# A change to a kernel

A Trainium2 kernel in raw Bass for eight cores. Each change is traced through the code before it is run; then its result is given, and at the end why.

## The inputs

From the reference program:

~~~python
kernel_name = 'mk_seq_postln_d1_jaxref_1024_d92851'
def setup_inputs(seed: int = 0):
    np.random.seed(seed)
    _w = jnp.asarray
    def _L0_attn_setup():
        import jax, jax.numpy as jnp
        import numpy as np
        import math
        D_MODEL = 1024
        N_HEADS = 16
        D_K = D_MODEL // N_HEADS
        MAX_REL = 32
        key = jax.random.key(seed)
        ks = jax.random.split(key, 8)
        B, S = (8, 1024)
        x = jax.random.normal(ks[0], (B, S, D_MODEL), dtype=jnp.float32)
        scale = 1.0 / math.sqrt(D_MODEL)
        Wq = jax.random.normal(ks[1], (D_MODEL, D_MODEL), dtype=jnp.float32) * scale
        Wk = jax.random.normal(ks[2], (D_MODEL, D_MODEL), dtype=jnp.float32) * scale
        Wv = jax.random.normal(ks[3], (D_MODEL, D_MODEL), dtype=jnp.float32) * scale
        Wo = jax.random.normal(ks[4], (D_MODEL, D_MODEL), dtype=jnp.float32) * scale
        b_o = jnp.zeros((D_MODEL,), dtype=jnp.float32)
        rel_k_emb = jax.random.normal(ks[5], (2 * MAX_REL + 1, D_K), dtype=jnp.float32) * 0.02
        rel_v_emb = jax.random.normal(ks[6], (2 * MAX_REL + 1, D_K), dtype=jnp.float32) * 0.02
        return {'x': x, 'Wq': Wq, 'Wk': Wk, 'Wv': Wv, 'Wo': Wo, 'b_o': b_o, 'rel_k_emb': rel_k_emb, 'rel_v_emb': rel_v_emb}
    _L0_attn_in = _L0_attn_setup()
    def _L0_ffn_setup():
        import jax, jax.numpy as jnp
        import numpy as np
        B, S, D_MODEL, D_HIDDEN = (4, 2048, 1024, 4096)
        def act_quant(x):
            scale = 127.0 / jnp.clip(jnp.max(jnp.abs(x), axis=-1, keepdims=True), 1e-05)
            return jnp.clip(jnp.round(x * scale), -128, 127) / scale
        def weight_quant(w):
            scale = 1.0 / jnp.clip(jnp.mean(jnp.abs(w)), 1e-05)
            return jnp.clip(jnp.round(w * scale), -1, 1) / scale
        def bit_linear(x, w):
            xq = x + jax.lax.stop_gradient(act_quant(x) - x)
            wq = w + jax.lax.stop_gradient(weight_quant(w) - w)
            return jnp.einsum('bsd,hd->bsh', xq, wq)
        def depthwise_conv1d(x_bcl, w, b):
            y = jax.lax.conv_general_dilated(x_bcl, w, window_strides=(1,), padding=[(1, 1)], dimension_numbers=('NCH', 'OIH', 'NCH'), feature_group_count=x_bcl.shape[1])
            return y + b[None, :, None]
        key = jax.random.key(seed)
        ks = jax.random.split(key, 5)
        lim1 = 1.0 / np.sqrt(D_MODEL)
        lim2 = 1.0 / np.sqrt(D_HIDDEN)
        limc = 1.0 / np.sqrt(3.0)
        return {'x': jax.random.normal(ks[0], (B, S, D_MODEL), dtype=jnp.float32), 'w1': jax.random.uniform(ks[1], (D_HIDDEN, D_MODEL), jnp.float32, -lim1, lim1), 'conv_w': jax.random.uniform(ks[2], (D_HIDDEN, 1, 3), jnp.float32, -limc, limc), 'conv_b': jax.random.uniform(ks[3], (D_HIDDEN,), jnp.float32, -limc, limc), 'w2': jax.random.uniform(ks[4], (D_MODEL, D_HIDDEN), jnp.float32, -lim2, lim2)}
    _L0_ffn_in = _L0_ffn_setup()
    _d = {
        "L0_attn_x": _L0_attn_in["x"],
        "L0_attn_Wq": _L0_attn_in["Wq"],
        "L0_attn_Wk": _L0_attn_in["Wk"],
        "L0_attn_Wv": _L0_attn_in["Wv"],
        "L0_attn_Wo": _L0_attn_in["Wo"],
        "L0_attn_b_o": _L0_attn_in["b_o"],
        "L0_attn_rel_k_emb": _L0_attn_in["rel_k_emb"],
        "L0_attn_rel_v_emb": _L0_attn_in["rel_v_emb"],
        "L0_ffn_w1": _L0_ffn_in["w1"],
        "L0_ffn_conv_w": _L0_ffn_in["conv_w"],
        "L0_ffn_conv_b": _L0_ffn_in["conv_b"],
        "L0_ffn_w2": _L0_ffn_in["w2"],
    }
    _x0 = _d["L0_attn_x"]
    _d["L0_attn_x"] = jax.random.normal(jax.random.fold_in(jax.random.key(seed), 1), (8, 2048, 1024), dtype=_x0.dtype)
    del _x0
    return _d
~~~

## The kernel

This version passes the check below. Parts that the changes do not touch are left out, as marked.

~~~python
import numpy as np
import concourse.bass as bass
import concourse.mybir as mybir
from contextlib import ExitStack
from concourse.bass_utils import run_bass_kernel_spmd
F32 = mybir.dt.float32
BF16 = mybir.dt.bfloat16
FP8 = mybir.dt.float8e4
AF = mybir.ActivationFunctionType
ALU = mybir.AluOpType
AX = mybir.AxisListType.X
RND_C = 1.5 * 2 ** 23
LOW = -3.0e38
S, D, H, DH = 2048, 1024, 16, 4096
NT, KC, HC = S // 128, D // 128, DH // 128
# ... lines 16 to 21 stand in the diff
CPAD = 8 * CW + 96
LP = 320
USLOT = 4 * 128 * (LP + 1)
FSLOT = 8 * 128 * LP
SB_BYTES = 212832
F0_AT = 80
ABS_AT = 24
ABS_LATE = 12
WS_AT = 44
class Prog:
    def __init__(self):
        self.nc = bass.Bass("TRN2", target_bir_lowering=False)
# ... lines 34 to 37 left out
    def _dram(self):
        dt = self.nc.dram_tensor
        self.x_in = dt("x_in", [S, D], F32, kind="ExternalInput")
        self.xt_in = dt("xt_in", [D, S], F32, kind="ExternalInput")
# ... lines 42 to 52 left out
        self.out_d = dt("out", [S, D], F32, kind="ExternalOutput")
        self.f_d = dt("f_d", [1, 2 * FSLOT + 256], BF16)
        self.u_d = dt("u_d", [1, 4 * USLOT], BF16)
        self.w1q_d = dt("w1q_d", [128, KC * DH], FP8)
        self.w2q_d = dt("w2q_d", [128, HC * D], FP8)
        self.x1_d = dt("x1_d", [S, D], F32)
    def _sbuf(self):
# ... lines 60 to 63 left out
        def at(name, cols, dtype, alias=None, rows=128):
            n = (cols * mybir.dt.size(dtype) + 31) & ~31
            off = top[0] if alias is None else alias
            if alias is None:
                top[0] += n
            return nc.alloc_sbuf_tensor_at(name, [rows, cols], dtype, offset=off)
        o_kt, o_qt, o_vh, o_vl, o_a = (base + 32768 * i for i in range(5))
        o_w = o_a + 65536
        top[0] = o_w
        self.kt = at("kt", 8 * S, BF16, o_kt)
        self.qt = at("qt", 8 * S, BF16, o_qt)
        self.vh = at("vh", NT * D, BF16, o_vh)
        self.vl = at("vl", NT * D, BF16, o_vl)
        self.xt = at("xt", KC * S, BF16, o_a)
        self.wk = at("wk", KC * D, BF16, o_a + 32768)
        self.wv = at("wv", KC * D, BF16, o_a + 32768)
        self.wq = at("wq", KC * D, BF16, o_a + 49152)
        K = 1024
        self.pt = at("pt", NPT * 1024, BF16, o_a)
        self.pw = at("pw", 8 * WIN, BF16, o_a + 12 * K)
        self.ut = at("ut", 2 * 1024, BF16, o_a + 15 * K)
# ... lines 85 to 90 stand in the diff
        self.m8 = at("m8", 32, F32, o_a + 29 * K + 384)
        self.onesf = at("onesf", 128, F32, o_a + 29 * K + 512)
        self.xr = [at("xr%d" % i, D, F32, o) for i, o in enumerate(
            (o_w + 4 * K, o_w + 8 * K, o_a, o_a + 4 * K, o_a + 8 * K))]
        self.bob = at("bob", D, F32, o_w + 4 * K)
        self.bop = at("bop", 2 * D, BF16, o_w + 8 * K)
        self.bo3 = at("bo3", D, BF16, o_w)
        self.ones3 = at("ones3", 128, BF16, o_w + 2 * K)
        self.wo = at("wo", KC * D, BF16, o_a + 32 * K)
        self.qtmp = at("qtmp", 3 * D, F32, o_a + 12 * K)
        self.xq = at("xq", 2 * D, BF16, o_a + 24 * K)
        self.w1q = at("w1q", KC * DH, FP8, o_kt)
        self.xq2 = at("xq2", HC * 512, BF16, o_qt)
        self.xqt = at("xqt", KC * S, BF16, o_vh)
        self.h2 = at("h2", HC * 512, F32, o_a)
        self.w2s = at("w2s", 3 * 4096, FP8, o_vl)
        self.y = at("y", 4 * D, F32, o_vl + 12 * K)
        self.acc2 = at("acc2", 2 * 512, F32, o_vl + 28 * K)
        self.habs = at("habs", 2048, F32, o_w + 4 * K)
# ... lines 110 to 120 left out
        self.ident = at("ident", 128, BF16)
# ... lines 122 to 137 left out
    def _psum(self):
        nc = self.nc
        self.pss = [nc.alloc_psum_tensor("pss%d" % i, [128, 1024], F32) for i in range(3)]
        self.psc = nc.alloc_psum_tensor("psc", [128, 512], F32)
        self.psm = nc.alloc_psum_tensor("psm", [128, 512], F32)
    def bank(self, i):
        if i < 6:
            return self.pss[i // 2][:, (i % 2) * 512:(i % 2) * 512 + 512]
        return self.psc[:, :] if i == 6 else self.psm[:, :]
    def _count(self):
        self.ej, n = {}, 0
        for T in range(NSTEP):
            a, s = divmod(T, 16)
            b, u = divmod(T - LAG, 16)
            if a + 1 < NPAIR and s < 4:
                self.ej["F", a + 1, s] = n
                n += 1
            if 0 <= b < NPAIR:
                self.ej["S", b, u] = n
                n += 2
# ... lines 158 to 163 stand in the diff
            if T == WS_AT + 2:
                self.ej["ws", 0, 0] = n
                n += 1
    def rbank(self, j):
        return self.bank(j % 3)
    def ebank(self, j):
        return self.bank(3 + j % 3)
    def window(self, t):
        return (32 if t == 0 else 0), (160 if t == NT - 1 else WIN)
    def kinds(self, g, u):
        r = u - 4 * g
# ... lines 175 to 180 left out
    def sp_consts(self, e):
# ... lines 182 to 184 left out
        e.dma_start(out=self.rv64[:, :], in_=bass.AP(self.rv_in, 64 * 64, [[0, 128], [1, 64]])).then_inc(s["c_in"], 16)
        e.dma_start(out=self.rv0[:, :], in_=bass.AP(self.rv_in, 0, [[0, 128], [1, 64]])).then_inc(s["c_in"], 16)
# ... lines 187 to 189 left out
        for i in range(2):
            e.dma_start(out=bass.AP(self.f_d, i * FSLOT, [[LP, 1024], [1, LP]]),
                        in_=bass.AP(self.zrow, 0, [[320, 128], [0, 8], [1, LP]])).then_inc(s["z_out"], 16)
        e.dma_start(out=bass.AP(self.u_d, 0, [[USLOT // 32, 128], [320, 16], [1, 320]]),
                    in_=bass.AP(self.zrow, 0, [[320, 128], [0, 16], [1, 320]])).then_inc(s["z_out"], 16)
        e.dma_start(out=bass.AP(self.u_d, 16 * 320, [[USLOT // 32, 128], [1, 16]]),
                    in_=self.zrow[:, 0:16]).then_inc(s["z_out"], 16)
        e.dma_start(out=bass.AP(self.f_d, 2 * FSLOT, [[256, 1], [1, 256]]),
                    in_=self.zrow[0:1, 0:256]).then_inc(s["z_out"], 16)
    def dve_consts(self, e):
        s = self.sem
        e.memset(self.zrow[:, :], 0.0).then_inc(s["c_set"], 1)
        e.memset(self.ident[:, :], 1.0)
# ... lines 203 to 218 left out
        e.tensor_scalar(self.gk[:, 0:128], bass.AP(self.rkt, 0, [[65, 128], [0, 128]]),
# ... lines 220 to 224 left out
    def gp_consts(self, e):
        s = self.sem
        e.wait_ge(s["c_set"], 2)
        e.affine_select(self.ident[:, :], self.ident[:, :], [[-1, 128]],
# ... lines 229 to 231 left out
    def gp_load(self, e):
        s = self.sem
        def part(dst, src, i, sem):
            e.dma_start(out=dst[:, i * 2048:(i + 1) * 2048],
                        in_=bass.AP(src, i * 256 * D, [[D, 128], [128 * D, 2], [1, D]])).then_inc(s[sem], 16)
# ... lines 237 to 239 left out
        def columns(nb, i, sem):
            e.dma_start(out=bass.AP(self.xt, i * 4 * S + nb * 512, [[KC * S, 128], [S, 4], [1, 512]]),
                        in_=bass.AP(self.xt_in, i * 512 * S + nb * 512, [[S, 128], [128 * S, 4], [1, 512]])
# ... lines 243 to 257 left out
        for hp in range(2):
# ... lines 259 to 269 left out
    def pe_proj(self, e):
        s = self.sem
        for kc in range(KC):
            if kc % 2 == 0:
                e.wait_ge(s["wk_in%d" % (kc // 2)], 16)
            if kc % 4 == 0:
                e.wait_ge(s["x_in0" + "ab"[kc // 4]], 16)
            for p in range(8):
                m = e.matmul(self.bank(p), self.wk[:, kc * D + p * 128: kc * D + p * 128 + 128],
                             self.xt[:, kc * S: kc * S + 512], start=(kc == 0), stop=(kc == KC - 1))
                if kc == KC - 1:
                    m.then_inc(s["proj_ps"], 1)
        for i in range(8, 96):
# ... lines 283 to 291 left out
            if i < 64:
# ... lines 293 to 297 left out
                for kc in range(KC):
                    m = e.matmul(o, w[:, kc * D + p * 128: kc * D + p * 128 + 128],
                                 self.xt[:, kc * S + nb * 512: kc * S + nb * 512 + 512],
                                 start=(kc == 0), stop=(kc == KC - 1))
            else:
# ... lines 303 to 305 left out
                for kc in range(KC):
                    m = e.matmul(o, self.xt[:, kc * S + tt * 128: kc * S + tt * 128 + 128],
                                 self.wv[:, kc * D + hf * 512: kc * D + hf * 512 + 512],
                                 start=(kc == 0), stop=(kc == KC - 1))
# ... lines 310 to 330 left out
    def proj_dst(self, i):
        t, nb, p = (self.kt if i < 32 else self.qt), (i % 32) // 8, i % 8
        return t[:, p * S + nb * 512: p * S + nb * 512 + 512]
    def act_proj(self, e):
        s = self.sem
        for i in range(0, ABS_AT, 2):
            e.wait_ge(s["proj_ps"], i + 1)
            e.activation(self.proj_dst(i), self.bank(i % 8), AF.Copy,
                         scale=1.0 if i < 32 else 0.125).then_inc(s["proj_act"], 1)
        for i in range(64 - ABS_LATE):
            if 44 <= i < 48:
                k = i - 44
                e.wait_ge(s["f0_ps"], k + 1)
                e.activation(self.fbuf[:, 2 * k * WIN:2 * k * WIN + 2 * WIN],
                             self.bank((F0_AT + k) % 8)[:, 0:2 * WIN], AF.Copy).then_inc(s["f0"], 1)
# ... lines 346 to 360 left out
    def load_w(self, e, i, sem):
        o = self.wst[:, i % 3 * 1024: i % 3 * 1024 + 1024]
        if i < 32:
            kc, c = i // 4, i % 4 * 1024
            e.dma_start(out=o, in_=self.w1_in[kc * 128:(kc + 1) * 128, c:c + 1024]).then_inc(sem, 16)
# ... lines 366 to 368 left out
    def dve_proj(self, e):
# ... lines 370 to 382 left out
        for i in range(64, 96):
# ... lines 384 to 386 left out
            for dst, rv in ((self.vh, self.rv64), (self.vl, self.rv0)):
                v = e.tensor_add(dst[:, c:c + 512].rearrange("p (h d) -> p h d", d=64),
                                 self.bank((i + 4 if i >= F0_AT else i) % 8).rearrange("p (h d) -> p h d", d=64),
                                 bass.AP(rv, 0, [[64, 128], [0, 8], [1, 64]]))
            v.then_inc(s["proj_dve"], 1)
    def q0(self, pr):
        return (pr % 8) * S + (pr // 8) * 512
    def pe_rel(self, e, pr, i):
        s = self.sem
        j = self.ej["F", pr, i]
        if j >= 3:
            e.wait_ge(s["e_done"], j - 2)
        hs = slice(i // 2 * 64, i // 2 * 64 + 64)
        for k in range(2):
            q = self.q0(pr) + (i % 2 * 2 + k) * 128
            m = e.matmul(self.ebank(j)[:, k * WIN:(k + 1) * WIN], self.qt[hs, q:q + 128], self.gk[hs, :],
                         start=(k == 0), stop=(k == 1))
        m.then_inc(s["e_ps"], 1)
    def band_part(self, T):
        pr, st = divmod(T, 16)
        tl, c = divmod(st, 4)
# ... lines 408 to 410 left out
    def pe_first(self, e, T):
        s = self.sem
        pr, st = divmod(T, 16)
        tl, c = divmod(st, 4)
        t = (pr // 8) * 4 + tl
        a, b = self.band_part(T)
        for hp in range(2):
            j = 2 * T + hp
            if j >= 3:
                e.wait_ge(s["mx"], j - 2)
            hs = slice(hp * 64, hp * 64 + 64)
            p = (pr % 8) * S
            m = e.matmul(self.rbank(j), self.qt[hs, p + t * 128: p + t * 128 + 128],
                         self.kt[hs, p + c * 512: p + c * 512 + 512], start=True, stop=a >= b)
            if a >= b:
                m.then_inc(s["r_ps"], 1)
    def pe_first_band(self, e, T):
        s = self.sem
        pr, st = divmod(T, 16)
        tl, c = divmod(st, 4)
# ... lines 431 to 435 left out
        for hp in range(2):
            cb = 96 + (hp * 4 + tl) * CW + a - base
            e.matmul(self.rbank(2 * T + hp)[:, a - 512 * c: b - 512 * c], self.ident[:, :],
                     self.cb[pr % 3][:, cb: cb + b - a], start=False, stop=True).then_inc(s["r_ps"], 1)
    def near(self, pr, u):
        return [tl for tl in range(4) if abs(u - (pr // 8) * 4 - tl) <= 1]
    def pe_second(self, e, pr, u):
        s = self.sem
        g, p = pr // 8, (pr % 8) * S
        j = self.ej["S", pr, u]
        q = self.q0(pr)
        near = self.near(pr, u)
        for hp in range(2):
            if j + hp >= 3:
                e.wait_ge(s["e_done"], j + hp - 2)
            hs = slice(hp * 64, hp * 64 + 64)
            e.matmul(self.ebank(j + hp), self.kt[hs, p + u * 128: p + u * 128 + 128],
                     self.qt[hs, q:q + 512], start=True, stop=False)
        if u == 0:
            e.wait_ge(s["e_done"], self.ej["M", pr, 0] + 1)
        for kind, c0, c1 in self.kinds(g, u):
            for hp in range(2):
                r = slice(hp * 64, hp * 64 + 64)
                o = pr % 2 * 512
                m = e.matmul(self.ebank(j + hp)[:, c0:c1], self.sel[kind][r, :],
                             self.mrow[r, o + c0:o + c1], start=False, stop=(not near and c1 == 512))
                if not near and c1 == 512:
                    m.then_inc(s["e_ps"], 1)
    def pe_second_band(self, e, pr, u):
        s = self.sem
        j = self.ej["S", pr, u]
        near = self.near(pr, u)
        for hp in range(2):
            for tl in near:
                cb = (hp * 4 + tl) * CW + 128 * (u - (pr // 8) * 4 - tl + 1)
                m = e.matmul(self.ebank(j + hp)[:, tl * 128:tl * 128 + 128],
                             self.cb[pr % 3][:, cb:cb + 128], self.ident[:, :], start=False, stop=(tl == near[-1]))
            if near:
                m.then_inc(s["e_ps"], 1)
    def pe_window(self, e, pr, i):
        s = self.sem
        hp = i // 2
        j = self.ej["W", pr, i]
        hs = slice(hp * 64, hp * 64 + 64)
        e.wait_ge(s["e_done"], j - 2)
        for k in range(2):
# ... lines 482 to 484 left out
            q, kb = self.q0(pr) + tl * 128, (pr % 8) * S + 128 * t - 32
            e.matmul(self.ebank(j)[:, k * WIN + w0:k * WIN + w1], self.qt[hs, q:q + 128],
                     self.kt[hs, kb + w0:kb + w1], start=(k == 0), stop=False)
    def pe_window_band(self, e, pr, i):
        s = self.sem
        j = self.ej["W", pr, i]
        w = [self.window((pr // 8) * 4 + i % 2 * 2 + k) for k in range(2)]
        if w[0] == w[1]:
            m = e.matmul(self.ebank(j)[:, 0:2 * WIN].rearrange("p (a c) -> p a c", c=WIN), self.ident[:, :],
                         bass.AP(self.cb[pr % 3], 96 + 2 * i * CW, [[CPAD, 128], [CW, 2], [1, WIN]]),
                         start=False, stop=True)
        else:
            for k in range(2):
                cb = 96 + (2 * i + k) * CW
# ... lines 499 to 504 stand in the diff
        e.wait_ge(s["e_done"], j - 2)
        e.wait_ge(s["m"], 8 * (pr + 1))
        for tl in range(4):
            m = e.matmul(self.ebank(j)[:, tl * 128:tl * 128 + 128], self.mcol[:, tl * 128:tl * 128 + 128],
                         self.ident[:, :], start=True, stop=True)
        m.then_inc(s["e_ps"], 1)
    def pe_av(self, e, pr, u):
        s = self.sem
        e.wait_ge(s["e_done"], self.ej["S", pr, u] + 2)
        if u == 0 and pr:
            e.wait_ge(s["nrm"], pr)
            e.wait_ge(s["ln"], 2 * pr - 1)
        vb, pb = u * D + (pr % 8) * 128, (16 * pr + u) % NPT * 1024
        for kind, c0, c1 in self.kinds(pr // 8, u):
            v = self.vl if kind else self.vh
            for hp in range(2):
                e.matmul(self.psc[hp * 64:hp * 64 + 64, c0:c1], v[:, vb + hp * 64:vb + hp * 64 + 64],
                         self.pt[:, pb + hp * 512 + c0:pb + hp * 512 + c1], start=(u == 0 and c0 == 0), stop=False)
            for hp in range(2 if kind == 2 else 0):
                e.matmul(self.psc[hp * 64:hp * 64 + 64, c0:c1], self.dmix[:, :],
                         self.pt[:, pb + hp * 512 + c0:pb + hp * 512 + c1], start=False, stop=False)
        for hp in range(2):
            m = e.matmul(self.psm[hp * 64:hp * 64 + 64, :], self.onesb[:, 0:64],
                         self.pt[:, pb + hp * 512:pb + hp * 512 + 512], start=(u == 0), stop=(u == 15))
        m.then_inc(s["avs"], 1)
# ... lines 530 to 536 stand in the diff
                             self.ut[:, ub:ub + 512], start=False, stop=(blk == 1))
        m.then_inc(s["av"], 1)
    def pe_attention(self, e):
        s = self.sem
        e.wait_ge(s["proj_act"], ABS_AT // 2)
        e.wait_ge(s["proj_dve"], 96 - ABS_AT // 2)
        e.wait_ge(s["c_ready"], 1)
        e.wait_ge(s["c_ident"], 1)
        for T in range(NSTEP + 1):
            a, st = divmod(T, 16)
            b, u = divmod(T - LAG, 16)
            if a + 1 < NPAIR and st < 4:
                self.pe_rel(e, a + 1, st)
            if 0 <= b < NPAIR:
                self.pe_second(e, b, u)
            if a < NPAIR:
                self.pe_first(e, T)
            if 0 <= b < NPAIR and u < 4:
                self.pe_window(e, b, u)
            if 0 <= b < NPAIR:
                self.pe_second_band(e, b, u)
            if a < NPAIR:
# ... lines 559 to 564 stand in the diff
                j = self.ej["ws", 0, 0]
                e.wait_ge(s["e_done"], j - 2)
                e.wait_ge(s["w_sc"], 1)
                e.matmul(self.ebank(j)[:, 0:2], self.onesf[:, :], self.sw[:, 6:8],
                         start=True, stop=True).then_inc(s["e_ps"], 1)
            if u == 0 and b >= 1:
                self.pe_av(e, b - 1, 15)
                self.pe_band(e, b - 1)
            if 0 <= b < NPAIR and u >= 2:
                if u == 2:
                    self.pe_av(e, b, 0)
                self.pe_av(e, b, u - 1)
    def act_rel(self, e, pr, i):
        s = self.sem
        j = self.ej["F", pr, i]
        e.wait_ge(s["e_ps"], j + 1)
        if pr >= 2 and i == 0:
            if pr == 2:
                e.wait_ge(s["f0_out"], 32)
            else:
                e.wait_ge(s["f_out"], 32 * (pr - 2))
        o = ((pr % 2) * 8 + 2 * i) * WIN
        e.activation(self.fbuf[:, o:o + 2 * WIN], self.ebank(j)[:, 0:2 * WIN], AF.Copy).then_inc(s["e_done"], 1)
    def act_exp(self, e, pr, u, hp):
        s = self.sem
        j, n = self.ej["S", pr, u] + hp, 16 * pr + u
        e.wait_ge(s["e_ps"], j + 1)
        if n >= NPT:
            e.wait_ge(s["avs"], n - NPT + 1)
        o = n % NPT * 1024 + hp * 512
        e.activation(self.pt[:, o:o + 512], self.ebank(j), AF.Exp).then_inc(s["e_done"], 1)
    def act_window(self, e, pr, i):
        s = self.sem
        j, hp = self.ej["W", pr, i], i // 2
        e.wait_ge(s["e_ps"], j + 1)
        if i % 2 == 0:
            e.wait_ge(s["u_out%d" % hp], 16 * pr)
        for k in range(2):
            n = 2 * i + k
            w0, w1 = self.window((pr // 8) * 4 + n % 4)
# ... lines 605 to 610 stand in the diff
        e.wait_ge(s["e_ps"], j + 1)
        if pr >= 2:
            e.wait_ge(s["av"], pr - 1)
        o = pr % 2 * 512
        e.activation(self.mrow[:, o:o + 512], self.ebank(j), AF.Copy).then_inc(s["e_done"], 1)
    def act_ln(self, e, pr):
        s = self.sem
        e.wait_ge(s["avs"], 16 * pr + 16)
        if pr:
            e.wait_ge(s["nrm"], pr)
        e.activation(self.rec[:, :], self.psm[:, :], AF.Ln).then_inc(s["ln"], 1)
    def act_inv(self, e, pr):
        s = self.sem
        e.wait_ge(s["ln"], 2 * pr + 1)
        e.activation(self.rec[:, :], self.rec[:, :], AF.Exp, scale=-1.0).then_inc(s["ln"], 1)
    def act_attention(self, e):
        s = self.sem
        e.wait_ge(s["proj_dve"], 96 - ABS_AT // 2)
        for T in range(NSTEP + 2):
            a, st = divmod(T, 16)
            b, u = divmod(T - LAG, 16)
            if a + 1 < NPAIR and st < 4:
                self.act_rel(e, a + 1, st)
            if 4 <= T < 4 + ABS_LATE:
                self.act_abs_w(e, 60 - ABS_LATE + T)
            if T == LAG:
                e.wait_ge(s["a_set"], 1)
            if 0 <= b < NPAIR:
                self.act_exp(e, b, u, 0)
            if u == 1 and b >= 1:
                self.act_ln(e, b - 1)
            if 0 <= b < NPAIR:
                self.act_exp(e, b, u, 1)
            if u == 1 and b >= 1:
# ... lines 645 to 650 stand in the diff
                j = self.ej["ws", 0, 0]
                e.wait_ge(s["e_ps"], j + 1)
                e.activation(self.sw[:, 8:10], self.ebank(j)[:, 0:2], AF.Copy).then_inc(s["e_done"], 1)
    def mxcol(self, pr, hp, tl, c):
        return ((pr % 2 * 2 + hp) * 4 + tl) * 6 + c
    def dve_max(self, e, T, hp):
        s = self.sem
        pr, st = divmod(T, 16)
        tl, c = divmod(st, 4)
        g = pr // 8
        edge = 128 * (4 * g + tl) - 32
# ... lines 662 to 664 left out
        e.wait_ge(s["r_ps"], j + 1)
        k = min(max(edge - 512 * c, 0), 512)
        if k:
            r = e.reduce_max(self.mx[:, o + c:o + c + 1], b[:, 0:k], axis=AX)
        if k < 512:
            n = o + c + (2 if tl == 0 else 1) if k == 0 else o + g + 1
            r = e.reduce_max(self.mx[:, n:n + 1], b[:, k:512], axis=AX)
        r.then_inc(s["mx"], 1)
    def dve_rowmax(self, e, pr, part):
# ... lines 674 to 676 left out
        mx = self.mx[:, pr % 2 * 48:pr % 2 * 48 + 48].rearrange("p (t c) -> p t c", c=6)
        dl = bass.AP(self.cb[pr % 3], 96, [[CPAD, 128], [CW, 8]])
        def col(i):
            return bass.AP(self.mcol, i, [[512, 128], [64, 2], [128, 4]])
        if part == 0:
            e.wait_ge(s["mx"], 32 * (pr + 1))
# ... lines 683 to 686 left out
            e.reduce_max(far, mx[:, :, 0:g + 1], axis=AX).then_inc(s["m"], 1)
            e.reduce_max(near, mx[:, :, g + 1:6], axis=AX).then_inc(s["m"], 1)
        if part == 1:
            e.wait_ge(s["m"], k + 2)
            e.tensor_add(far, far, dl).then_inc(s["m"], 1)
            if pr:
                e.wait_ge(s["e_ps"], self.ej["M", pr - 1, 0] + 1)
# ... lines 694 to 696 left out
        if part == 2:
            e.wait_ge(s["m"], k + 5)
            if pr:
                e.wait_ge(s["e_done"], self.ej["W", pr - 1, 3] + 1)
# ... lines 701 to 704 left out
    def dve_normalise(self, e, pr):
        s = self.sem
        e.wait_ge(s["av"], pr + 1)
        e.wait_ge(s["ln"], 2 * pr + 2)
        q = self.q0(pr)
        e.tensor_mul(self.qt[:, q:q + 512], self.psc[:, :], self.rec[:, :]).then_inc(s["nrm"], 1)
    def dve_attention(self, e):
        s = self.sem
        e.wait_ge(s["proj_ps"], 96)
        e.memset(self.mx[:, :], LOW).then_inc(s["mlow"], 1)
        e.wait_ge(s["mlow"], 1)
        for T in range(NSTEP + 2):
            a, st = divmod(T, 16)
            b, u = divmod(T - LAG, 16)
            if a < NPAIR:
                if st == 0 and a >= 2:
                    e.wait_ge(s["m"], 8 * (a - 1))
                if st == 0 and a in (16, 17, 24, 25):
                    n = (16, 17, 24, 25).index(a)
                    e.memset(bass.AP(self.mx, a % 2 * 48 + a // 8, [[96, 128], [24, 2]]), LOW).then_inc(s["mlow"], 1)
                    e.wait_ge(s["mlow"], n + 2)
                self.dve_max(e, T, 0)
            if 1 <= a <= NPAIR and st < 2:
                self.dve_rowmax(e, a - 1, 2 * st)
            if a < NPAIR:
                self.dve_max(e, T, 1)
            if 1 <= a <= NPAIR and st == 0:
# ... lines 732 to 734 left out
            if T == 16 * 24 + LAG - 2:
                for hp in range(2):
                    e.wait_ge(s["u_out%d" % hp], 16 * 24)
                e.memset(bass.AP(self.pw, 3 * WIN + 160, [[8 * WIN, 128], [4 * WIN, 2], [1, 32]]),
# ... lines 739 to 745 left out
    def dve_wscale(self, e):
        s, sw = self.sem, self.sw
        e.wait_ge(s["e_done"], self.ej["ws", 0, 0] + 1)
# ... lines 749 to 753 left out
    def gp_ternary(self, e):
# ... lines 755 to 759 left out
        for i in range(64):
# ... lines 761 to 773 left out
            else:
                e.dma_start(out=bass.AP(self.w2q_d, (i - 32) * 512, [[HC * D, 128], [HC * 512, 2], [1, 512]]),
# ... lines 776 to 780 left out
    def sp_rel_out(self, e, pr, hp):
        s = self.sem
        e.wait_ge(s["e_done"], self.ej["F", pr, 2 * hp + 1] + 1)
        if pr >= 2 and hp == 0:
            self.skewed(e, pr - 2)
        self.rel_out(e, pr, hp, s["f_out"])
    def rel_out(self, e, pr, hp, sem):
        par = pr % 2
        e.dma_start(out=bass.AP(self.f_d, par * FSLOT + hp * 4 * 128 * LP, [[LP, 128], [128 * LP, 4], [1, WIN]]),
                    in_=bass.AP(self.fbuf, (par * 8 + 4 * hp) * WIN, [[16 * WIN, 128], [WIN, 4], [1, WIN]])
# ... lines 791 to 796 left out
    def sp_rel_back(self, e, pr):
        s = self.sem
        e.wait_ge(s["f_out"], 32 * pr)
        if pr == 2:
            e.wait_ge(s["a_set"], 1)
        if pr >= 3:
            e.wait_ge(s["av"], pr - 2)
        self.rel_back(e, pr, s["c_skew%d" % (pr % 3)])
    def rel_back(self, e, pr, sem):
        par = pr % 2
        for hp in range(2):
            e.dma_start(out=bass.AP(self.cb[pr % 3], 96 + 4 * hp * CW, [[CPAD, 128], [CW, 4], [1, WIN]]),
                        in_=bass.AP(self.f_d, par * FSLOT + hp * 4 * 128 * LP + 127,
                                    [[LP - 1, 128], [128 * LP, 4], [1, WIN]])).then_inc(sem, 16)
    def sp_window(self, e, pr, hp):
        s, par = self.sem, pr % 2
        e.wait_ge(s["e_done"], self.ej["W", pr, 2 * hp + 1] + 1)
# ... lines 814 to 833 stand in the diff
        for a in range(NPAIR + 1):
            b = a - 1
            if a + 1 < NPAIR:
                for hp in range(2):
                    self.sp_rel_out(e, a + 1, hp)
            if a == 0:
                self.sp_abs(e, 67 - ABS_LATE, 69 - ABS_LATE)
            if b >= 0:
                self.sp_window(e, b, 0)
            if a + 1 < NPAIR:
                self.sp_rel_back(e, a + 1)
# ... lines 845 to 870 left out
    def sp_oproj(self, e):
# ... lines 872 to 874 left out
        e.dma_start(out=self.bob[:, :], in_=bass.AP(self.bo_in, 0, [[0, 128], [1, D]])).then_inc(s["bo_in"], 16)
        e.dma_start(out=self.cw[:, :], in_=self.cw_in[:, :]).then_inc(s["cwb_in"], 16)
        e.dma_start(out=self.cbi[:, :], in_=self.cb_in[:, :]).then_inc(s["cwb_in"], 16)
        e.wait_ge(s["bo"], 8)
        self.sp_x(e, 0)
        self.sp_x(e, 1)
        e.wait_ge(s["av"], NPAIR)
        for tt in range(2, 5):
            self.sp_x(e, tt)
        e.wait_ge(s["nrm"], NPAIR)
        for i in range(4):
            e.dma_start(out=self.w1q[:, i * 8192:(i + 1) * 8192],
                        in_=self.w1q_d[:, i * 8192:(i + 1) * 8192]).then_inc(s["w1q_in"], 16)
        for tt in range(NT):
# ... lines 889 to 897 stand in the diff
    def pe_oproj(self, e):
        s = self.sem
        e.wait_ge(s["wo_in"], 64)
# ... lines 901 to 906 stand in the diff
                for kc in range(KC):
                    e.matmul(self.pss[tt % 3][:, hf * 512:(hf + 1) * 512],
                                 self.qt[:, kc * S + tt * 128: kc * S + tt * 128 + 128],
                                 self.wo[:, kc * D + hf * 512: kc * D + hf * 512 + 512],
                                 start=(kc == 0), stop=False)
# ... lines 912 to 917 stand in the diff
        s = self.sem
        x = self.xr[tt % 5][:, :]
        e.wait_ge(s["o_ps"], tt + 1)
        e.wait_ge(s["xr_in%d" % (tt % 5)], 16 * (tt // 5 + 1))
        e.tensor_add(x, self.pss[tt % 3][:, :], x).then_inc(s["z"], 1)
        e.wait_ge(s["z"], tt + 1)
        e.bn_stats(self.st1(tt, 0, 6), x[:, 0:512])
        e.bn_stats(self.st1(tt, 6, 6), x[:, 512:1024]).then_inc(s["bn"], 1)
        e.wait_ge(s["bn"], 2 * tt + 1)
        e.bn_aggr(self.st1(tt, 12, 2), self.st1(tt, 0, 12).rearrange("p (a c) -> p a c", c=6)).then_inc(s["bn"], 1)
    def dve_inv1(self, e, tt):
# ... lines 929 to 935 left out
        s = self.sem
        e.wait_ge(s["xh"], tt + 1)
        e.tensor_reduce(self.st1(tt, 17), self.xr[tt % 5][:, :], axis=AX, op=ALU.max,
                        apply_absolute_value=True).then_inc(s["n1"], 1)
        e.wait_ge(s["n1"], 5 * tt + 3)
        e.tensor_scalar(self.st1(tt, 18), self.st1(tt, 17), 1e-5, 1.0 / 127.0, ALU.max, ALU.mult).then_inc(s["n1"], 1)
        e.wait_ge(s["n1"], 5 * tt + 4)
        e.tensor_scalar(self.st1(tt, 20), self.st1(tt, 18), self.sw[:, 0:1], None, ALU.mult)
        e.reciprocal(self.st1(tt, 19), self.st1(tt, 18)).then_inc(s["n1"], 1)
    def dve_quant1(self, e, tt):
# ... lines 946 to 952 stand in the diff
        for i in range(NT + 3):
            if 1 <= i <= NT:
                self.dve_inv1(e, i - 1)
            if i >= 3:
                e.wait_ge(self.sem["n1"], 5 * (i - 2))
                self.dve_quant1(e, i - 3)
                e.wait_ge(self.sem["xq1"], i - 2)
            if i < NT:
                self.dve_sum1(e, i)
            if 1 <= i <= NT:
# ... lines 963 to 983 stand in the diff
        return (self.pss[1][:, 512:1024], self.pss[2][:, 0:512], self.pss[2][:, 512:1024], self.psc[:, :])[tl]
    def sp_w2(self, e, q):
        s = self.sem
        if q >= 3:
            e.wait_ge(s["f2"], q - 2)
        c = q % 8 * 4096
        e.dma_start(out=self.w2s[:, q % 3 * 4096: q % 3 * 4096 + 4096],
# ... lines 991 to 998 stand in the diff
            self.sp_w2(e, q)
        for b in range(4):
            for tl in range(4):
                r = b * 512 + tl * 128
                if b:
                    e.wait_ge(s["out%d" % tl], 16 * b)
                e.dma_start(out=self.y[:, tl * D:(tl + 1) * D],
                            in_=self.x1_d[r:r + 128, :]).then_inc(s["y_in%d" % tl], 16)
            for q in range(8 * b + 5 if b else 3, 8 * b + 13):
                if q < 32:
# ... lines 1009 to 1014 left out
        for tl in range(4):
            e.wait_ge(s["out%d" % tl], 64)
    def pe_f1(self, e, f):
# ... lines 1018 to 1021 left out
        for kc in range(KC):
            m = e.matmul(self.f1bank(f), self.w1q[:, kc * DH + hc * 128: kc * DH + hc * 128 + 128],
                         self.xqt[:, kc * S + b * 512: kc * S + b * 512 + 512],
                         start=(kc == 0), stop=(kc == KC - 1))
# ... lines 1026 to 1042 left out
            for tl in range(4):
                if q and j % 4 == 0 and i == 0:
                    e.wait_ge(s["ev"], 4 * (q // 4 - 1) + tl + 1)
                m = self.pe_f2_one(e, q, i, tl)
        if c == 3:
            m.then_inc(s["f2"], 1)
    def pe_f2_one(self, e, q, i, tl):
        hc = q % 4 * 8 + i
        return e.matmul(self.f2bank(tl), self.xq2[:, hc * 512 + tl * 128: hc * 512 + tl * 128 + 128],
                        self.w2s[:, q % 3 * 4096 + i * 512: q % 3 * 4096 + i * 512 + 512],
                        start=(hc == 0), stop=(hc == HC - 1))
# ... lines 1054 to 1062 stand in the diff
        if b:
            e.wait_ge(s["q"], HC * b)
        else:
            e.wait_ge(s["hl_pre"], 2)
        for tl in range(4):
            m = e.matmul(self.psm[:, tl * 128:(tl + 1) * 128], self.acc2[:, tl * 128:(tl + 1) * 128],
                         self.identf[:, :], start=True, stop=True, is_transpose=True)
        m.then_inc(s["am_T"], 1)
        if b < 3:
            self.pe_f1(e, n + 1)
        e.wait_ge(s["s2"], 4 * (b + 1))
        for tl in range(4):
            m = e.matmul(self.psm[:, tl * 128:(tl + 1) * 128], self.s2c[:, tl * 128:(tl + 1) * 128],
                         self.identf[:, :], start=True, stop=True)
        m.then_inc(s["s2_ps"], 1)
        if b < 3:
# ... lines 1079 to 1087 stand in the diff
                             bass.AP(self.xqt, kc * S + 511, [[KC * S, 128], [512, 3], [1, 2]]),
                             start=(kc == 0), stop=(kc == KC - 1))
        m.then_inc(s["hal_ps"], 1)
        e.wait_ge(s["z"], NT)
        for b in range(5):
            for j in range(8):
                for c in range(4):
                    if b < 4 and not (b and j == 0 and c < 3):
                        self.pe_f1(e, b * HC + 4 * j + c)
                    if b:
                        self.pe_f2(e, b - 1, j, c)
# ... lines 1099 to 1113 left out
    def act_abs(self, e, b, v):
# ... lines 1115 to 1120 left out
        else:
            if v >= 3:
                e.wait_ge(s["ab"], 16 * b + v - 2)
            elif b:
                e.wait_ge(s["ab"], 16 * b)
            o = self.habs[:, v % 2 * 1024:v % 2 * 1024 + 1024]
        e.activation(o, self.h2[:, v * 1024:(v + 1) * 1024], AF.Abs).then_inc(s["sa"], 1)
    def act_ffn(self, e):
        s = self.sem
        e.wait_ge(s["cwb_in"], 32)
        for b in range(4):
            for j in range(8):
                f = b * HC + 4 * j
                if f == 0:
                    e.wait_ge(s["x1_out2"], 16 * 3)
# ... lines 1136 to 1144 stand in the diff
                self.act_ident(e, f + 1)
                if j:
                    self.act_abs(e, b, 2 * j - 1)
                if b >= 2 and j == 1:
                    self.act_sd2(e, b - 2)
                if b >= 2 and j == 2:
                    for tl in range(4):
                        self.act_norm2(e, b - 2, tl)
                self.act_ident(e, f + 2)
                self.act_ident(e, f + 3)
                if f == 0:
                    for m in range(2):
                        e.wait_ge(s["x1_out%d" % m], 16 * ((NT - m + 4) // 5))
# ... lines 1158 to 1165 left out
    def act_sd2(self, e, b):
        s = self.sem
        e.wait_ge(s["n2"], 18 * b + 16)
        e.activation(self.n2s[:, 8:12], bass.AP(self.n2s, 1, [[16, 128], [2, 4]]), AF.Sqrt,
# ... lines 1170 to 1175 left out
        e.activation(y, y, AF.Identity, bias=self.neg2[:, tl:tl + 1],
                     scale=self.n2s[:, 12 + tl:13 + tl]).then_inc(s["yn"], 1)
# ... lines 1178 to 1211 left out
    def dve_scale2(self, e, b):
# ... lines 1213 to 1215 left out
        e.reduce_max(q2[:, 0:4], self.psm[:, :].rearrange("p (t c) -> p t c", c=128), axis=AX).then_inc(s["s2"], 1)
# ... lines 1217 to 1222 left out
        e.tensor_scalar(self.s2c[:, :].rearrange("p (t c) -> p t c", c=128),
                        bass.AP(self.q2, 8, [[20, 128], [1, 4], [0, 128]]), 127.0, None,
                        ALU.mult).then_inc(s["s2"], 1)
    def dve_mul2(self, e, b, p):
# ... lines 1227 to 1230 left out
        e.tensor_mul(h, h, bass.AP(self.psm, 0, [[512, 128], [0, 2], [1, 512]])).then_inc(s["qm"], 2)
# ... lines 1232 to 1256 left out
        for tl in range(4):
# ... lines 1258 to 1261 left out
        for tl in range(4):
# ... lines 1263 to 1265 left out
    def dve_inv2(self, e, b):
# ... lines 1267 to 1270 left out
        e.scalar_tensor_tensor(self.neg2[:, :], bass.AP(self.n2s, 0, [[16, 128], [2, 4]]), -1.0, n2[:, 12:16],
                               ALU.mult, ALU.mult).then_inc(s["n2"], 1)
    def dve_ffn(self, e):
# ... lines 1274 to 1276 left out
        cwj = [bass.AP(self.cw, tap * HC, [[3 * HC, 128], [1, HC], [0, 3]]) for tap in (0, 2)]
        ps = self.psm[:, 0:HC * 6].rearrange("p (c t a) -> p c t a", t=3, a=2)
# ... lines 1279 to 1333 left out
                self.dve_absmax(e, b, 14)
                if b:
                    for tl in range(4):
                        self.dve_out(e, b - 1, 1, tl)
                self.dve_absmax(e, b, 15)
                self.dve_fold(e, b)
                self.dve_scale2(e, b)
        for tl in range(4):
            self.dve_out(e, 3, 1, tl)
        self.dve_stats2(e, 3)
        self.dve_inv2(e, 3)
# ... lines 1345 to 1353 stand in the diff
        nc = self.nc
        self.a2 = [self.q2[:, 12:16], self.q2[:, 16:20]]
        with ExitStack() as ctx:
            self.sem = {n: ctx.enter_context(nc.semaphore("s_" + n)) for n in self.SEMS}
            block = ctx.enter_context(nc.Block())
            @block.tensor
            def _(e):
                self.pe_proj(e)
                self.pe_attention(e)
                self.pe_oproj(e)
                self.pe_ffn(e)
# ... lines 1365 to 1423 left out
~~~

## The check

Each version is built for the chip and then run in the instruction-level simulator with its race detector on. The run must end, and the outputs must be finite and agree with the reference within bounds. A version can fail by a data race, a semaphore race, a deadlock, NaN or inf, wrong values, a read of memory that it has not written, or a refusal by the build. The simulator fills memory that was never written with NaN and refuses most reads of bytes that still belong to an earlier tile.

## Change 1, to the kernel above

~~~diff
--- before.py
+++ after.py
@@ -16,6 +16,7 @@
 NPAIR = 32
 LAG = 20
 NSTEP = 16 * NPAIR + LAG
+XSTEPS = (8, 9, 14, 15)
 NPT = 6
 WIN = 192
 CW = WIN + 96
@@ -85,6 +86,7 @@
         self.mrow = at("mrow", 2 * 512, BF16, o_a + 19 * K)
         self.mcol = at("mcol", 512, BF16, o_a + 21 * K)
         self.rec = at("rec", 512, F32, o_a + 22 * K)
+        self.us = at("us", 1024, BF16, o_a + 30 * K)
         self.fbuf = at("fbuf", 2 * 8 * WIN, BF16, o_a + 53 * K)
         self.cb = [at("cb%d" % i, CPAD, BF16, o_a + o * K) for i, o in enumerate((59, 48, 24))]
         self.mx = at("mx", 2 * 48, F32, o_a + 29 * K)
@@ -158,6 +160,9 @@
             if 0 <= b < NPAIR and u < 4:
                 self.ej["W", b, u] = n
                 n += 1
+            if 0 <= b < NPAIR and u in XSTEPS:
+                self.ej["X", b, XSTEPS.index(u)] = n
+                n += 1
             if 1 <= a <= NPAIR and s == 2:
                 self.ej["M", a - 1, 0] = n
                 n += 1
@@ -499,6 +504,17 @@
                 m = e.matmul(self.ebank(j)[:, k * WIN + w[k][0]:k * WIN + w[k][1]], self.ident[:, :],
                              self.cb[pr % 3][:, cb + w[k][0]:cb + w[k][1]], start=False, stop=(k == 1))
         m.then_inc(s["e_ps"], 1)
+    def pe_turn(self, e, pr, i):
+        s = self.sem
+        j = self.ej["X", pr, i]
+        e.wait_ge(s["e_done"], j - 2)
+        if i % 2 == 0:
+            e.wait_ge(s["us"], 16 * (2 * pr + i // 2 + 1))
+        for tl in range(4):
+            c = tl * 256 + i % 2 * 128
+            m = e.matmul(self.ebank(j)[:, tl * 128:tl * 128 + 128], self.us[:, c:c + 128], self.ident[:, :],
+                         start=True, stop=True)
+        m.then_inc(s["e_ps"], 1)
     def pe_mrow(self, e, pr):
         s = self.sem
         j = self.ej["M", pr, 0]
@@ -530,7 +546,8 @@
     def pe_band(self, e, pr):
         s = self.sem
         for hp in range(2):
-            e.wait_ge(s["ut%d" % hp], 32 * (pr + 1))
+            if hp == 0:
+                e.wait_ge(s["e_done"], self.ej["X", pr, 3] + 1)
             for blk in range(2):
                 ub = hp * 1024 + blk * 512
                 m = e.matmul(self.psc[hp * 64:hp * 64 + 64, :], self.rvd[:, blk * 64:blk * 64 + 64],
@@ -559,6 +576,8 @@
                 self.pe_first_band(e, T)
             if 0 <= b < NPAIR and u < 4:
                 self.pe_window_band(e, b, u)
+            if 0 <= b < NPAIR and u in XSTEPS:
+                self.pe_turn(e, b, XSTEPS.index(u))
             if 1 <= a <= NPAIR and st == 2:
                 self.pe_mrow(e, a - 1)
             if T == WS_AT + 2:
@@ -605,6 +624,13 @@
             a = e.activation(self.pw[:, n * WIN + w0:n * WIN + w1], self.ebank(j)[:, k * WIN + w0:k * WIN + w1],
                              AF.Exp, bias=self.m8[:, 24 + n:25 + n])
         a.then_inc(s["e_done"], 1)
+    def act_turn(self, e, pr, i):
+        s = self.sem
+        j = self.ej["X", pr, i]
+        e.wait_ge(s["e_ps"], j + 1)
+        if pr:
+            e.wait_ge(s["av"], pr)
+        e.activation(self.ut[:, i * 512:i * 512 + 512], self.ebank(j), AF.Copy).then_inc(s["e_done"], 1)
     def act_mrow(self, e, pr):
         s = self.sem
         j = self.ej["M", pr, 0]
@@ -645,6 +671,8 @@
                 self.act_inv(e, b - 1)
             if 0 <= b < NPAIR and u < 4:
                 self.act_window(e, b, u)
+            if 0 <= b < NPAIR and u in XSTEPS:
+                self.act_turn(e, b, XSTEPS.index(u))
             if 1 <= a <= NPAIR and st == 2:
                 self.act_mrow(e, a - 1)
             if T == WS_AT + 2:
@@ -814,20 +842,20 @@
         if pr == 24 and hp == 0:
             e.wait_ge(s["a_set"], 2)
         if pr >= 2:
-            e.wait_ge(s["ut%d" % hp], 32 * (pr - 1))
+            e.wait_ge(s["us"], 16 * (2 * (pr - 2) + hp + 1))
         e.dma_start(out=bass.AP(self.u_d, (par * 2 + hp) * USLOT + 127, [[LP, 128], [128 * (LP + 1), 4], [1, WIN]]),
                     in_=bass.AP(self.pw, hp * 4 * WIN, [[8 * WIN, 128], [WIN, 4], [1, WIN]])
                     ).then_inc(s["u_out%d" % hp], 16)
     def sp_band(self, e, pr, hp):
         s, par = self.sem, pr % 2
         e.wait_ge(s["u_out%d" % hp], 16 * (pr + 1))
-        if pr:
-            e.wait_ge(s["av"], pr)
-        for blk in range(2):
-            o = hp * 1024 + blk * 512
-            e.dma_start(out=self.ut[:, o:o + 512],
-                        in_=bass.AP(self.u_d, (par * 2 + hp) * USLOT + blk * 128, [[LP + 1, 512], [1, 128]]),
-                        transpose=True).then_inc(s["ut%d" % hp], 16)
+        if hp:
+            e.wait_ge(s["e_ps"], self.ej["X", pr, 1] + 1)
+        elif pr:
+            e.wait_ge(s["e_ps"], self.ej["X", pr - 1, 3] + 1)
+        e.dma_start(out=self.us[:, :].rearrange("p (t c) -> p t c", c=256),
+                    in_=bass.AP(self.u_d, (par * 2 + hp) * USLOT, [[LP + 1, 128], [128 * (LP + 1), 4], [1, 256]])
+                    ).then_inc(s["us"], 16)
     def sp_attention(self, e):
         s = self.sem
         e.wait_ge(s["proj_dve"], 96 - ABS_AT // 2)
@@ -889,9 +917,6 @@
             m = tt % 5
             e.wait_ge(s["xh"], tt + 1)
             e.dma_start(out=self.x1_d[tt * 128:(tt + 1) * 128, :], in_=self.xr[m][:, :]).then_inc(s["x1_out%d" % m], 16)
-            e.wait_ge(s["xq1"], tt + 1)
-            e.dma_start(out=self.xqt[:, :].rearrange("p (k t) -> p k t", t=S)[:, :, tt * 128:(tt + 1) * 128],
-                        in_=self.xq[:, tt % 2 * D: tt % 2 * D + D], transpose=True).then_inc(s["xqt%d" % (tt % 2)], 16)
             if tt + 5 < NT:
                 e.wait_ge(s["x1_out%d" % m], 16 * (tt // 5 + 1))
                 self.sp_x(e, tt + 5)
@@ -901,6 +926,8 @@
         e.wait_ge(s["bo"], 8)
         e.wait_ge(s["nrm"], NPAIR)
         for tt in range(NT):
+            if tt >= 5:
+                self.pe_turn_xq(e, tt - 5)
             if tt >= 3:
                 e.wait_ge(s["z"], tt - 2)
             for hf in range(2):
@@ -912,6 +939,18 @@
                 m = e.matmul(self.pss[tt % 3][:, hf * 512:(hf + 1) * 512], self.ones3[:, :],
                              self.bo3[:, hf * 512:hf * 512 + 512], start=False, stop=True)
             m.then_inc(s["o_ps"], 1)
+        for tt in range(NT - 5, NT - 3):
+            self.pe_turn_xq(e, tt)
+    def pe_turn_xq(self, e, tt):
+        s = self.sem
+        e.wait_ge(s["xq1"], tt + 1)
+        if tt:
+            e.wait_ge(s["xqt"], 2 * tt)
+        for kc in range(KC):
+            m = e.matmul((self.psc, self.psm)[kc // 4][:, kc % 4 * 128:kc % 4 * 128 + 128],
+                         self.xq[:, tt % 2 * D + kc * 128: tt % 2 * D + kc * 128 + 128], self.ident[:, :],
+                         start=True, stop=True)
+        m.then_inc(s["xt_ps"], 1)
     def st1(self, tt, i, n=1):
         return self.st[:, tt % 3 * 22 + i:tt % 3 * 22 + i + n]
     def dve_sum1(self, e, tt):
@@ -946,7 +985,7 @@
         s = self.sem
         e.wait_ge(s["qt1"], tt + 1)
         if tt >= 2:
-            e.wait_ge(s["xqt%d" % (tt % 2)], 16 * (tt // 2))
+            e.wait_ge(s["xt_ps"], tt - 1)
         e.tensor_scalar(self.xq[:, tt % 2 * D: tt % 2 * D + D], self.qtmp[:, tt % 3 * D: tt % 3 * D + D], RND_C,
                         self.st1(tt, 20), ALU.subtract, ALU.mult).then_inc(s["xq1"], 1)
     def dve_norm1(self, e):
@@ -963,21 +1002,28 @@
                 self.dve_scale1(e, i - 1)
     def act_norm1(self, e):
         s = self.sem
-        for i in range(NT + 1):
-            if i >= 1:
+        for i in range(NT + 4):
+            if 1 <= i <= NT:
                 x = self.xr[(i - 1) % 5][:, :]
                 e.wait_ge(s["n1"], 5 * (i - 1) + 2)
                 e.activation(x, x, AF.Identity, bias=self.st1(i - 1, 16), scale=self.st1(i - 1, 15)).then_inc(s["xh"], 1)
             if i < NT:
                 e.wait_ge(s["bn"], 2 * i + 2)
                 e.activation(self.st1(i, 14), self.st1(i, 13), AF.Sqrt, bias=self.epsc[:, :]).then_inc(s["sd1"], 1)
-            if i >= 1:
+            if 1 <= i <= NT:
                 e.wait_ge(s["n1"], 5 * i)
                 e.wait_ge(s["xh"], i)
                 if i >= 4:
                     e.wait_ge(s["xq1"], i - 3)
                 e.activation(self.qtmp[:, (i - 1) % 3 * D: (i - 1) % 3 * D + D], self.xr[(i - 1) % 5][:, :], AF.Identity,
                              bias=self.rndc[:, :], scale=self.st1(i - 1, 19)).then_inc(s["qt1"], 1)
+            if i >= 4:
+                e.wait_ge(s["xt_ps"], i - 3)
+                for g in range(2):
+                    o = self.xqt[:, g * 4 * S:(g + 1) * 4 * S].rearrange("p (k t) -> p k t", t=S)
+                    t = (i - 4) * 128
+                    e.activation(o[:, :, t:t + 128], (self.psc, self.psm)[g][:, :].rearrange("p (k t) -> p k t", t=128),
+                                 AF.Copy).then_inc(s["xqt"], 1)
     def f1bank(self, f):
         return (self.pss[0][:, 0:512], self.pss[0][:, 512:1024], self.pss[1][:, 0:512])[f % 3]
     def f2bank(self, tl):
@@ -991,8 +1037,7 @@
                     in_=self.w2q_d[:, c:c + 4096]).then_inc(s["w2_in%d" % (q % 3)], 16)
     def sp_ffn(self, e):
         s = self.sem
-        for m in range(2):
-            e.wait_ge(s["xqt%d" % m], 16 * 8)
+        e.wait_ge(s["xqt"], 2 * NT)
         for m in range(5):
             e.wait_ge(s["x1_out%d" % m], 16 * ((NT - m + 4) // 5))
         for q in range(3):
@@ -1054,9 +1099,6 @@
     def pe_scale2(self, e, b):
         s = self.sem
         n = b * HC + HC
-        if b == 0:
-            for m in range(2):
-                e.wait_ge(s["xqt%d" % m], 16 * 8)
         if b < 3:
             self.pe_f1(e, n)
         e.wait_ge(s["ab"], 16 * (b + 1))
@@ -1079,9 +1121,10 @@
             self.pe_f1(e, n + 2)
     def pe_ffn(self, e):
         s = self.sem
+        for tt in range(NT - 3, NT):
+            self.pe_turn_xq(e, tt)
         e.wait_ge(s["w1q_in"], 64)
-        e.wait_ge(s["xqt0"], 16 * 7)
-        e.wait_ge(s["xqt1"], 16 * 6)
+        e.wait_ge(s["xqt"], 2 * NT)
         for hc in range(HC):
             for kc in range(KC):
                 m = e.matmul(self.psm[:, hc * 6:hc * 6 + 6], self.w1q[:, kc * DH + hc * 128: kc * DH + hc * 128 + 128],
@@ -1136,9 +1179,6 @@
                     e.wait_ge(s["x1_out3"], 16 * 3)
                 if f == 4:
                     e.wait_ge(s["x1_out4"], 16 * 3)
-                if f == 12:
-                    for m in range(2):
-                        e.wait_ge(s["xqt%d" % m], 16 * 8)
                 self.act_ident(e, f)
                 if j:
                     self.act_silu(e, b, 2 * j - 1)
@@ -1345,9 +1385,9 @@
     SEMS = """c_in c_set c_ready c_ident z_out a_set cb_set f0_ps f0 f0_out c0_skew wk_in0 wk_in1 wk_in2 wk_in3
         wq_in wv_in wo_in x_in0a x_in0b x_in1 x_in2 x_in3
         proj_ps proj_act proj_dve a_in0 a_in1 a_in2 w_abs w_sc w_in0 w_in1 w_in2 w_tern w_out0 w_out1 w_out2
-        r_ps mx m mlow e_ps e_done f_out c_skew0 c_skew1 c_skew2 avs av ln nrm u_out0 u_out1 ut0 ut1
+        r_ps mx m mlow e_ps e_done f_out c_skew0 c_skew1 c_skew2 avs av ln nrm u_out0 u_out1 us xt_ps
         bo_in xr_in0 xr_in1 xr_in2 xr_in3 xr_in4 bo o_ps z bn n1 xh qt1 xq1 sd1 sd2
-        x1_out0 x1_out1 x1_out2 x1_out3 x1_out4 xqt0 xqt1 w1q_in
+        x1_out0 x1_out1 x1_out2 x1_out3 x1_out4 xqt w1q_in
         cwb_in hal_ps hl_pre f1 id cv0 cv hl si sa ab am_T s2 s2_ps qm q f2 ev n2 yn
         w2_in0 w2_in1 w2_in2 y_in0 y_in1 y_in2 y_in3 out0 out1 out2 out3""".split()
     def build(self):
~~~

### Trace

1. Hunks in order.
- `XSTEPS = (8, 9, 14, 15)`.
- `us`: 1024 BF16 at `o_a + 30 * K`.
- `_count`: entry "X" between "W" and "M".
- `pe_turn`: four matmuls of `us` with `ident` into `ebank(j)`; `us`, `e_done`, `e_ps`.
- `pe_band` waits `e_done` instead of `ut0`/`ut1`.
- `act_turn`: `ebank(j)` to `ut`. Calls are added in both attention loops.
- `sp_window`/`sp_band`: a plain DMA `u_d` to `us`, semaphore `us`, replaces two transposing DMAs.
- `sp_oproj` drops the wait `xq1 >= tt + 1` and the transposing DMA into `xqt`.
- `pe_oproj`, `pe_turn_xq`, `pe_ffn`: transposes of `xq` through `psc`/`psm`; `xt_ps`.
- `dve_quant1` waits `xt_ps`; `act_norm1` copies PSUM to `xqt`, semaphore `xqt`.
- `sp_ffn`, `pe_scale2`, `act_ffn`: old `xqt0`/`xqt1` waits replaced or dropped. `SEMS` follows.

2. Space for `us`. `onesf` starts at 29K+512 and holds 128*4 = 512 B, so it ends at 30K. `us` is 2048 B, 30K to 32K, and `wo` starts at `o_a + 32 * K`. `xt` spans o_a to 32K, but `us` is first written after window results that follow all projections on the PE. No printed alias lies there during attention; lines 110 to 120 are left out.

3. Addresses. `pw` goes to tl*128*321 + 127 + 320r + c. The read is tl*128*321 + 321r + c', so c' = c + 127 - r. The last read in a block is 127*321 + 255 = 41022, below 41088. The zero fill covers 5120 + 16 = 5136 = USLOT/32 elements per row, over 128 rows, so every byte has been written. `us` column tl*256 + blk*128 transposed lands at `ut` column i*512 + tl*128 + r with i = 2hp + blk. `pe_band` reads hp*1024 + blk*512, the same place.

4. Operand legality. `us` and `ident` are both BF16, and the output is 512 fp32, one bank. Each of the four `start=True` matmuls is a group of its own on disjoint columns. The Trainium skill's PSUM page says `first_mm` clears bits, not data, so the earlier blocks keep their values. ACT may read PSUM and write SBUF.

5. Does the count match issue order? With LAG = 20, u = (st - 4) mod 16. At st = 2, u = 14, and one T holds F, S, S, X, M. PE issues `pe_rel`, `pe_second`, the bands, `pe_turn`, `pe_mrow`; ACT does rel, exp, exp, turn, mrow. With F = j0 these are j0 to j0+4 on both engines. X at j0+3 waits `e_done >= j0+1`, which frees the bank that F used. M waits j0+2. The ring holds.

6. `us` ordering. `sp_band(pr,1)` waits X(pr,1), and PE reached that after `us >= 16*(2pr+1)`, so the first DMA is complete and read. `sp_band(pr,0)` waits X(pr-1,3). At pr = 0 the values are 16 and 32; at pr = 31 they are 1008 and 1024. Only one DMA is in flight on the semaphore at a time, so no partial counts mix. `sp_window(2,0)` waits 16, the read of slot 0 by pair 0. These close.

7. Deadlock in attention? `sp_window(a-1,0)` waits T = 16a+5; X(a-1,0) is at 16a+12, X(a-1,1) at 16a+13, X(a-1,2) at 16a+18. SP's next iteration waits F from T = 16a+16 on, ending at 16a+19. If both `sp_band` calls sit in iteration a, all is issued in time. Their call lines are left out. `act_turn(pr,0)` needs `av >= pr`, from `pe_band(pr-1)` at u = 0, eight steps earlier. The last X is at T = 31*16 + 35 = 531, and `pe_band(31)` follows at T = 532, inside `range(NSTEP + 1)`. Its single wait on X(pr,3) covers all four `ut` blocks because ACT increments in order.

8. `pe_turn_xq`: kc 0 to 3 go to `psc`, 4 to 7 to `psm`. `psc`'s last reader finishes before `nrm >= NPAIR`, and `psm`'s `Ln` read lies before that through `ln`. Turn tt waits `xqt >= 2 * tt`, meaning both ACT copies of tt-1. ACT iteration i waits `xt_ps >= i - 3`, turn i-4, which PE issues at its tt = i+1 before the `z` wait. Turn i-4 needs `xq1 >= i - 3`, done in DVE iteration i-1. At i = 4: turn 0, PE tt = 5, after output projection 4, which needs `z >= 2`. No cycle appears. The tail runs turns 11, 12, then 13 to 15, 16 in all; ACT ends at i = 19, turn 15, `xqt` = 32 = 2*NT.

9. `xq` reuse: `dve_quant1(tt)` waits `xt_ps >= tt - 1`, so turn tt-2 has read its slot. `act_ffn` dropped its f = 12 wait, which guarded `xq` under `h2` (12*2 KiB = 24K). ACT itself has waited `xt_ps >= 16`, so that closes.

10. Removed waits in `sp_oproj`. The old order was `xh >= tt+1`, store to `x1_d`, `xq1 >= tt+1`, transpose, then `x1_out` wait and `self.sp_x(e, tt + 5)`. That last call refills `xr[tt % 5]`. Which readers of `xr[tt % 5]` exist after `xh`? DVE: `e.tensor_reduce(self.st1(tt, 17), self.xr[tt % 5][:, :], ...)`, which itself waits `xh >= tt + 1`. ACT: the `qtmp` activation reading `self.xr[(i - 1) % 5]`, which waits `n1 >= 5*i`, after that reduce. The old `xq1 >= tt+1` came after `qt1 >= tt+1` in `dve_quant1`, hence after both reads.

11. Does something else order them now? Take tt = 0. SP waits `xh >= 1`, issues the store from `xr0`, waits `x1_out0 >= 16`, then issues the load of row block 5 into `xr0`. `xh` is 1 as soon as ACT's normalising write finishes. The reduce on `xr0` and the ACT read into `qtmp` start only after that same event. The `x1_out0` semaphore says only that the store has ended. No printed SP wait on `n1`, `qt1` or `xq1` remains between them. A middle trip, tt = 6 with `xr1`, has the same shape; the last is tt = 10, which loads block 15 into `xr0`. SP's earlier waits on `xh` concern earlier blocks and do not cover it. Two unordered pairs result: DMA write against DVE read, and DMA write against ACT read.

12. Could `sp_x` hold the missing wait? Its body is left out. The caller prints the slot-reuse wait `x1_out%d` itself, and the first five calls need none, which suggests a bare DMA; it is not proved. The store's latency may let the reads finish first in time, but time is not an order.

13. Remaining: `sp_ffn` and `pe_ffn` wait `xqt >= 2 * NT` before later use; PE's halo matmuls into `psm` follow that. `pe_scale2` is covered by the same earlier PE wait. `SEMS` drops `ut0`, `ut1`, `xqt0`, `xqt1`, and the printed lines no longer use them.

14. Weighing: the attention half closes on its printed waits. The removed `xq1` wait was also the only printed guard on refilling `xr`, and nothing replaced it. The forecast is a data race on `xr`, first at tt = 0 between the load of block 5 and the reads of block 0. The residual doubt is the unseen `sp_x`.

Verdict before the run: it fails with a data race (chance of passing: 14 in 100).

### Result

The version failed with a data race.

~~~text
RaceCondition: Single-core race (core 0)
WRITE(xr0_65) without proper synchronization with prior op READ(xr0_65) which is Activation instruction #1713, but this WRITE is only synchronized with Activation instructions through #1711. The current op is SDMA packets on HWDGE queue of SP (qSPDynamicHW) engines 0,1,2,3,4,5,6,7,8,9,10,11,12,13,14,15 (#339 on engine 0).
Prior Instruction I-20641 : ACT Activation out=[dt.float32@qtmp_75_set:[[3072, 128], [1, 1024]]] in=[dt.float32@xr0_65_set:[[1024, 128], [1, 1024]], dt.float32@rndc_112_set:[[1, 128], [1, 1]], dt.float32@st_111_set+19:[[66, 128], [1, 1]], 0] func=ActivationFunctionType.Identity  update:S[s_qt1]++1
Current Instruction I-27169 :  SP DMACopy out=[dt.float32@xr0_65_set:[[1024, 128], [1, 1024]]] in=[dt.float32@x_in_set+655360:[[1024, 128], [1, 1024]]] queue=qSPDynamicHW mode=Copy oob_is_err=True cce_op=AluOpType.bypass single_packet=False ant_dge_precooked=True  update:S[s_xr_in0]+=16
~~~

## Trying a fix

Steps 10 and 11 found this fault. The WRITE to `xr0_65`, I-27169, loads from x_in+655360 = 5 * 128 * 1024: block 5. ACT #1713, I-20641, is the unordered read into `qtmp`. A repair must make each refill wait until that read ends; `qt1 >= tt + 1` does so.

~~~diff
--- before.py
+++ after.py
@@ -919,4 +919,5 @@
             e.dma_start(out=self.x1_d[tt * 128:(tt + 1) * 128, :], in_=self.xr[m][:, :]).then_inc(s["x1_out%d" % m], 16)
             if tt + 5 < NT:
+                e.wait_ge(s["qt1"], tt + 1)
                 e.wait_ge(s["x1_out%d" % m], 16 * (tt // 5 + 1))
                 self.sp_x(e, tt + 5)
~~~

The ACT read raises `qt1` itself, and it waits `n1 >= 5 * i`, which follows the DVE reduce, so one wait covers both readers. No cycle shows: `qt1 >= tt + 1` needs `xq1 >= tt - 2` and PE turns up to `tt - 4`, all on blocks loaded earlier than `tt + 5`. The count tops at 11 of 16. Attention ran without a report before the first fault; the left-out feed-forward lines, which may have leaned on the old `xqt` order, are the main remaining risk. Chance of passing: 86 in 100.

The patched version passed the check.

The pass confirms that `qt1 >= tt + 1` orders the refill behind both reads, and that no second fault was hidden, in attention or feed-forward, as far as the simulator checks (the patched version was not run on a chip). It cures the fault and keeps the whole change. With it, SP issues the refill and the stores behind it only after the `qtmp` read. Restoring `xq1 >= tt + 1` would also serve, but would wait for more than the reads.

## Why change 1 failed

The deciding rule comes from the code and the message: a semaphore orders only what precedes its increment, so `xh` and `x1_out%d` say nothing of reads that follow the normalising write. Before the change the wait on `xq1` in front of the transposing DMA also protected the refill. A chip is exposed too: the Trainium skill's architecture overview says that engines synchronise only through semaphores and calls unsynced access a real hazard.

The trace in hindsight. Steps 10 and 11 decided it. The message names the ACT read of step 11; the DVE reduce that step also lists is unordered by the same code, though not the pair reported.

Step 14's "the only printed guard on refilling `xr`" holds for these two reads alone: the `x1_out` wait still guards the refill against the store.

Step 12 rested on the unseen body of `sp_x`; the message settles that no wait there covers the ACT read. Step 7 assumed where the `sp_band` calls stand, on left-out lines; the patched version shows that attention completes in the simulator. The `xq` reuse of step 9 and the handshake of step 8 also passed there.

To carry over. When a wait is removed, alone or together with the DMA behind it, list every later instruction on that queue that relied on the wait, especially a refill of a buffer whose other readers signal through a different semaphore.
